# A change to a kernel

A Trainium2 kernel in Tile for eight cores. Each change is traced through the code before it is run; then its result is given, and at the end why.

## The inputs

From the reference program:

~~~python
kernel_name = 'mk_xattn_seq_d1_seqx_r2_9f31bb'
~~~

The reference program's inputs, by name, type and shape, before any split over the cores:

~~~text
x: bfloat16 [16, 512, 512]
ctx_1024: bfloat16 [16, 512, 512]
L0_xattn_wq: bfloat16 [512, 512]
L0_xattn_wk: bfloat16 [512, 512]
L0_xattn_wv: bfloat16 [512, 512]
L0_xattn_bq: bfloat16 [512]
L0_xattn_bk: bfloat16 [512]
L0_xattn_bv: bfloat16 [512]
L0_xattn_wo: bfloat16 [512, 512]
L0_xattn_bo: bfloat16 [512]
L0_xattn_ln1_g: bfloat16 [512]
L0_xattn_ln1_b: bfloat16 [512]
L0_xattn_ln2_g: bfloat16 [512]
L0_xattn_ln2_b: bfloat16 [512]
L0_xattn_w1: bfloat16 [512, 2048]
L0_xattn_b1: bfloat16 [2048]
L0_xattn_w2: bfloat16 [2048, 512]
L0_xattn_b2: bfloat16 [512]
~~~

## The kernel

This version passes the check below.

~~~python
from collections import deque
from contextlib import ExitStack
import ml_dtypes
import numpy as np
import concourse.bass as bass
import concourse.tile as tile
from concourse import mybir
from concourse.libnrt import PhysicalAddress, get_dma_mask_from_physical
from concourse.replica_groups import logical_to_physical_core_id
BF = mybir.dt.bfloat16
F32 = mybir.dt.float32
ACT = mybir.ActivationFunctionType
ALU = mybir.AluOpType
W = "L0_xattn_"
B, S, D, H, HD, FF = 2, 512, 512, 16, 32, 2048
NEG = -1e30
EPS = 1e-5
SCALE = 1.0 / 32.0 ** 0.5
SHIFT = 416.0
SUM_LO, SUM_HI = 1e-33, 1e36
def input_shard_spec():
    s = (("core_a", "core_b", "hbm"), None, None)
    return {"x": s, "ctx_1024": s}
def _tables():
    p = np.arange(128)
    t = np.zeros((128, 5 * 128 + 512), np.float32)
    t[:, 0:128] = np.eye(128)
    for r in range(4):
        for c in (128, 256):
            t[32 * r, c:c + 128] = -1.0
            t[32 * r + 27, c:c + 128] = SHIFT
        t[:, 384 + 32 * r + 27] = 1.0
        for i in range(26):
            d = p - 5 * i
            t[32 * r + 1 + i, 128:256] = np.where(d < 0, 0.0, 2.0 ** (25.0 * np.clip(d, 0, 5)))
            v = np.where((d >= 0) & (d < 5), -(2.0 ** (-25.0 * np.clip(d, 0, 4) - 10)), 0.0)
            t[:, 384 + 32 * r + 1 + i] = v
            t[32 * r + 1 + i, 512:640] = v
    t[:, 640:1152] = np.where(np.arange(512)[None, :] <= p[:, None] + 384, 0.0, NEG)
    return t.astype(ml_dtypes.bfloat16)
def _send_all(tc, every, mine, store):
    n = len(mine)
    with tc.collective(replica_groups=[list(range(8))], shared_outs=[e[:] for e in every], sems=n) as cc:
        for arm in tc.SwitchCoreId([mybir.EngineType.Pool, mybir.EngineType.SP], n=128):
            rank = arm.logical % 8
            base = arm.logical - rank
            dst = logical_to_physical_core_id(base, arm.node_id_4)
            pa = PhysicalAddress.from_phys(dst, node_id=arm.node_id_4)
            if rank == 0:
                cc.wait_entry_barrier(synchronizes=[e[:] for e in every])
                cnt = 0
                for r in range(1, 8):
                    src = logical_to_physical_core_id(base + r, arm.node_id_4)
                    cnt += get_dma_mask_from_physical(src, dst).bit_count()
                for i in range(n):
                    cc.wait_inc(cc.sems[i], cnt, acquire=[every[i][:]])
                    store(i)
            else:
                mask = get_dma_mask_from_physical(int(arm) % 128, dst)
                for i in range(n):
                    cc.remote_dma(every[i][:, rank - 1, :], mine[i][:], remote_sem=cc.sems[i],
                                  pid=pa.pnc, routing_id=pa.rid, dma_engine_mask=mask)
def kernel(tc, ins, outs):
    nc = tc.nc
    out = outs[0]
    x_in, c_in = ins["x"], ins["ctx_1024"]
    w = lambda n: ins[W + n]
    P = 128
    PE, ACTE, DVE = mybir.EngineType.PE, mybir.EngineType.Activation, mybir.EngineType.DVE
    POOL = mybir.EngineType.Pool
    with ExitStack() as st:
        def pool(name, bufs=1, **kw):
            return st.enter_context(tc.tile_pool(name=name, bufs=bufs, **kw))
        const = pool("const")
        work = pool("work", 2)
        ps_att = pool("ps_att", 3, space=bass.MemoryType.PSUM)
        ps_mm = pool("ps_mm", 2, space=bass.MemoryType.PSUM)
        PARTS = [(i, 0, D) for i in range(6)] + [(i, h * D // 2, D // 2) for i in (6, 7) for h in range(2)]
        mine = [const.tile([P, n], BF, name=f"mine{j}") for j, (_, _, n) in enumerate(PARTS)]
        x2 = [[const.tile([P, D], F32, name=f"x2_{b}_{t}") for t in range(4)] for b in range(B)]
        wo_t = const.tile([P, 4, D], BF, name="wo")
        w1_t = const.tile([P, 4, FF], BF, name="w1")
        w2_t = const.tile([P, 16, D], BF, name="w2")
        attn_st = st.enter_context(ExitStack())
        ap_ = attn_st.enter_context(tc.tile_pool(name="attn", bufs=1))
        raw_st = attn_st.enter_context(ExitStack())
        raw = raw_st.enter_context(tc.tile_pool(name="raw", bufs=1, side="right"))
        tok = lambda ap, b: ap[b].rearrange("(t p) d -> p t d", p=P)
        kxn = lambda ap: ap.rearrange("(k p) n -> p k n", p=P)
        ctxTs = [raw.tile([P, 4, S], BF, name=f"ctxT{b}") for b in range(B)]
        x_t = [(const, raw)[b].tile([P, 4, D], BF, name=f"xin{b}") for b in range(B)]
        wk_t, wq_t, wv_t = (raw.tile([P, 4, D], BF, name=n) for n in ("wk", "wq", "wv"))
        consts = const.tile([P, 5 * P + 512], BF, name="consts")
        vecs = [const.tile([n, P], BF, name=f"vecs{n}") for n in (16, 24)]
        bob = const.tile([P, D], BF, name="bob")
        b2b = const.tile([P, D], BF, name="b2b")
        tab = nc.inline_tensor(_tables(), name="attn_tables")
        for half, names in enumerate(((("ln1_g", 4), ("ln1_b", 4), ("bq", 4), ("bv", 4)),
                                      (("ln2_g", 4), ("ln2_b", 4), ("b1", 16)))):
            row = 0
            for n, r in names:
                nc.gpsimd.dma_start(out=vecs[half][row:row + r, :], in_=w(n).rearrange("(r p) -> r p", p=P))
                row += r
        half = lambda t, ap, h: nc.scalar.dma_start(out=t[0][:, 2 * h:2 * h + 2, :], in_=tok(ap, 0)[:, 2 * h:2 * h + 2, :])
        cols = lambda t, n, h, q=nc.sync: q.dma_start(out=t[:, :, 256 * h:256 * h + 256],
                                                      in_=kxn(w(n))[:, :, 256 * h:256 * h + 256])
        nc.sync.dma_start_transpose(out=ctxTs[0][:], in_=c_in[0])
        cols(wk_t, "wk", 0, nc.scalar)
        half(x_t, x_in, 0)
        cols(wk_t, "wk", 1, nc.scalar)
        half(x_t, x_in, 1)
        nc.sync.dma_start(out=consts[:, 0:P], in_=tab[:, 0:P])
        nc.sync.dma_start(out=wv_t[:], in_=kxn(w("wv")))
        cols(wq_t, "wq", 0)
        nc.sync.dma_start(out=consts[:, P:], in_=tab[:, P:])
        cols(wq_t, "wq", 1)
        nc.sync.dma_start(out=x_t[1][:], in_=tok(x_in, 1))
        nc.sync.dma_start_transpose(out=ctxTs[1][:], in_=c_in[1])
        nc.sync.dma_start(out=wo_t[:], in_=kxn(w("wo")))
        nc.sync.dma_start(out=bob[:], in_=w("bo")[:].partition_broadcast(P))
        nc.sync.dma_start(out=b2b[:], in_=w("b2")[:].partition_broadcast(P))
        nc.sync.dma_start(out=w1_t[:], in_=kxn(w("w1")))
        nc.sync.dma_start(out=w2_t[:], in_=kxn(w("w2")))
        ident, umask, negsel, vcols, vT = (consts[:, i * P:(i + 1) * P] for i in range(5))
        cmask = consts[:, 5 * P:5 * P + 512]
        mhalf = const.tile([P, 1], F32, name="mhalf")
        nc.gpsimd.memset(mhalf[:], -0.5)
        negc = const.tile([P, 1], F32, name="negc")
        nc.gpsimd.memset(negc[:], -SHIFT * SCALE)
        warm = const.tile([P, 1], F32, name="warm")
        nc.scalar.activation(out=warm[:], in_=negc[:], func=ACT.Exp)
        vt = [ap_.tile([P, 4, H, HD + 1], BF, name=f"v{b}") for b in range(B)]
        for b in range(B):
            nc.gpsimd.memset(vt[b][:, :, :, HD:HD + 1], 1.0)
        mx = [const.tile([P, P], BF, name=f"mx{i}") for i in range(2)]
        fb = attn_st.enter_context(tc.tile_pool(name="exact", bufs=1))
        mxs = fb.tile([P, 4, P], BF, name="mxs")
        vec = [const.tile([P, n], F32, name=f"vec{n}") for n in (16, 24)]
        V_G1, V_B1, V_BQ, V_BV, V_G2, V_B2, V_FF = 0, 4, 8, 12, 16, 20, 24
        vcol = lambda base, i: vec[base // 16][:, base % 16 + i:base % 16 + i + 1]
        recs_t = const.tile([P, 16, 8], F32, name="recs")
        recs = [recs_t[:, 8 * b:8 * b + 8, :] for b in range(B)]
        kTs = [ap_.tile([P, 4, S], BF, name=f"kT{b}") for b in range(B)]
        qTs = [ap_.tile([P, 4, S], BF, name=f"qT{b}") for b in range(B)]
        oTs = [const.tile([P, 4, S], BF, name=f"oT{b}") for b in range(B)]
        kT, qT, oT = ([[t[:, g, :] for g in range(4)] for t in ts] for ts in (kTs, qTs, oTs))
        def ln_stats(src):
            s6 = work.tile([P, 6], F32, name="s6", bufs=4)
            mv = work.tile([P, 2], F32, name="mv", bufs=4)
            nc.vector.bn_stats(out=s6[:], in_=src)
            nc.vector.bn_aggr(out=mv[:], in_=s6[:])
            rstd = work.tile([P, 1], F32, name="rstd", bufs=4)
            rsqrt(rstd[:], mv[:, 1:2])
            return mv[:], rstd[:]
        def rsqrt(dst, var):
            n = var.shape[-1]
            nc.gpsimd.tensor_scalar(out=dst, in0=var, scalar1=EPS, scalar2=None, op0=ALU.add)
            nc.gpsimd.tensor_tensor(out=dst, in0=dst, in1=mhalf[:].to_broadcast([P, n]) if n > 1 else mhalf[:], op=ALU.pow)
        def ln_apply(src, dst, stats, eng):
            mv, rstd = stats
            if eng is nc.vector:
                eng.tensor_scalar(out=dst, in0=src, scalar1=mv[:, 0:1], scalar2=rstd, op0=ALU.subtract, op1=ALU.mult)
                return
            nmr = work.tile([P, 1], F32, name="nmr", bufs=4)
            nc.gpsimd.tensor_scalar(out=nmr[:], in0=mv[:, 0:1], scalar1=rstd, scalar2=-1.0, op0=ALU.mult, op1=ALU.mult)
            affine(eng, dst, src, rstd, nmr[:])
        def att_bf():
            return ps_att.tile([P, 2048], BF, name="att")
        def transpose4(srcs, ps=None):
            ps = ps or ps_mm.tile([P, 1024], BF, name="mm")
            for t, s in enumerate(srcs):
                nc.tensor.transpose(ps[:, t * P:(t + 1) * P], s, ident)
            return ps[:, 0:len(srcs) * P]
        def affine(eng, dst, src, scale, bias):
            if eng is nc.scalar:
                nc.scalar.activation(out=dst, in_=src, func=ACT.Identity, scale=scale, bias=bias)
            else:
                eng.tensor_scalar(out=dst, in0=src, scalar1=scale, scalar2=bias, op0=ALU.mult, op1=ALU.add)
        def copy(eng, dst, src):
            if eng is nc.scalar:
                nc.scalar.copy(out=dst, in_=src)
            else:
                eng.tensor_copy(out=dst, in_=src)
        ctxT = [[ctxTs[b][:, c, :] for c in range(4)] for b in range(B)]
        xT = [[raw.tile([P, S], BF, name=f"xT{c}", bufs=2) for c in range(4)] for b in range(B)]
        ctxC = raw.tile([P, 4, S], BF, name="ctxC")
        cmean = raw.tile([P, 4], F32, name="cmean")
        def center_ctx1():
            nc.vector.tensor_reduce(out=cmean[:], in_=ctxTs[1][:, :, 0:P], axis=mybir.AxisListType.X, op=ALU.add)
            nc.gpsimd.tensor_scalar(out=cmean[:], in0=cmean[:], scalar1=-1.0 / P, scalar2=None, op0=ALU.mult)
            for c in range(4):
                nc.gpsimd.tensor_scalar(out=ctxC[:, c, :], in0=ctxTs[1][:, c, :], scalar1=1.0, scalar2=cmean[:, c:c + 1],
                                        op0=ALU.mult, op1=ALU.add)
        xr = raw.tile([P, 4, S], BF, name="xr")
        xn = [[raw.tile([P, D], BF, name=f"xn{t}", bufs=1) for t in range(4)] for b in range(B)]
        mv4, ve4 = ([work.tile([P, n], F32, name=f"{m}{b}", bufs=1) for b in range(B)]
                         for m, n in (("mv4", 8), ("ve4", 4)))
        def ln_x_stats(b, t):
            s6 = work.tile([P, 6], F32, name="s6", bufs=4)
            nc.vector.bn_stats(out=s6[:], in_=x_t[b][:, t, :])
            nc.vector.bn_aggr(out=mv4[b][:, 2 * t:2 * t + 2], in_=s6[:])
        def ln_x_scale(b, lo, hi):
            mv = mv4[b][:].rearrange("p (t s) -> p t s", s=2)
            rsqrt(ve4[b][:, lo:hi], mv[:, lo:hi, 1])
        def ln_x_apply(b, t, eng):
            ln_apply(x_t[b][:, t, :], xn[b][t][:], (mv4[b][:, 2 * t:2 * t + 2], ve4[b][:, t:t + 1]), eng)
        def ln_x1(t):
            ln_x_stats(1, t)
            ln_x_scale(1, t, t + 1)
            if t < 3:
                ln_x1_out(t, nc.gpsimd)
        def ln_x1_out(t, eng):
            ln_x_apply(1, t, eng)
            nc.sync.dma_start_transpose(out=xr[:, :, t * P:(t + 1) * P], in_=xn[1][t][:])
        def finish_x1(c, eng):
            affine(eng, xT[1][c][:], xr[:, c, :], vcol(V_G1, c), vcol(V_B1, c))
        def add_bo(b):
            for t in range(4):
                nc.gpsimd.tensor_tensor(out=x2[b][t][:], in0=x_t[b][:, t, :], in1=bob[:], op=ALU.add)
        def tr_x(b, c, eng, ps=None):
            ps = transpose4([xn[b][t][:, c * P:(c + 1) * P] for t in range(4)], ps)
            affine(eng, xT[b][c][:], ps, vcol(V_G1, c), vcol(V_B1, c))
        def att_bank():
            return ps_att.tile([P, 2, 512], F32, name="att")[:, 0, :]
        def gemm(lhs, rhs, n=4, ps=None):
            ps = ps or ps_mm.tile([P, 512], F32, name="mm")
            for k in range(n):
                nc.tensor.matmul(ps[:], lhsT=lhs(k), rhs=rhs(k), start=k == 0, stop=k == n - 1)
            return ps
        def proj_k(b, g, eng=nc.vector, ps=None):
            ps = gemm(lambda k: wk_t[:, k, g * P:(g + 1) * P], lambda k: ctxC[:, k, :] if b else ctxT[b][k], ps=ps)
            if b:
                copy(eng, kT[b][g], ps[:])
                return
            jk = work.tile([P, P], BF, name="jk")
            km = work.tile([P, 1], F32, name="km", bufs=4)
            nc.vector.tensor_scalar(out=jk[:], in0=ps[:, 0:P], scalar1=-1.0 / P, scalar2=0.0, op0=ALU.mult, op1=ALU.add,
                                    accum_out=km[:])
            eng.activation(out=kT[b][g], in_=ps[:], func=ACT.Identity, bias=km[:], scale=1.0)
        def proj_q(b, g, eng=nc.vector, ps=None):
            ps = gemm(lambda k: wq_t[:, k, g * P:(g + 1) * P], lambda k: xT[b][k][:], ps=ps)
            if eng is nc.scalar:
                eng.activation(out=qT[b][g], in_=ps[:], func=ACT.Identity, bias=vcol(V_BQ, g), scale=1.0)
            else:
                eng.tensor_scalar(out=qT[b][g], in0=ps[:], scalar1=vcol(V_BQ, g), scalar2=None, op0=ALU.add)
        def proj_v(b, t, eng=nc.vector, ps=None):
            ps = gemm(lambda k: ctxT[b][k][:, t * P:(t + 1) * P], lambda k: wv_t[:, k, :], ps=ps)
            copy(eng, vt[b][:, t, :, 0:HD], ps[:].rearrange("p (h e) -> p h e", h=H))
        rows = [slice(32 * r, 32 * r + 32) for r in range(4)]
        N_OF = [512, 384, 256, 128]
        def att_tiles():
            return [ps_att.tile([P, 2, 512], F32, name="att") for _ in range(2)]
        def scores(ps, off, k, q, kt):
            for r in range(4):
                nc.tensor.matmul(ps[r // 2][:, r % 2, off:off + N_OF[kt]], lhsT=k[rows[r], kt * P:(kt + 1) * P],
                                 rhs=q[rows[r], kt * P:S], start=True, stop=False)
        def first_scores(ps, off, b, g):
            for r in range(4):
                nc.tensor.matmul(ps[r // 2][:, r % 2, off:off + P], lhsT=qT[b][g][rows[r], 0:P],
                                 rhs=kT[b][g][rows[r], 0:P], start=True, stop=False)
            for r in range(4):
                nc.tensor.matmul(ps[r // 2][:, r % 2, off:off + P], lhsT=vT[rows[r], :], rhs=umask[rows[r], :],
                                 start=False, stop=True)
            for pr in range(2):
                nc.vector.tensor_reduce(out=mx[g % 2][:].rearrange("p (r c) -> p r c", r=4)[:, 2 * pr:2 * pr + 2, 0:1],
                                        in_=ps[pr][:, :, off:off + P], axis=mybir.AxisListType.X, op=ALU.max)
        def wall(ps, off, rhs, stop=True):
            for r in range(4):
                nc.tensor.matmul(ps[r // 2][:, r % 2, off:off + P], lhsT=umask[rows[r], :], rhs=rhs[rows[r], :],
                                 start=False, stop=stop)
        def expo(ps, n, name):
            pt = ap_.tile([P, 4, n], BF, name=name, bufs=2)
            exp_into(pt, ps, n)
            return pt
        def exp_into(pt, ps, n):
            for pr in range(2):
                nc.scalar.activation(out=pt[:, 2 * pr:2 * pr + 2, :], in_=ps[pr][:, :, 0:n], func=ACT.Exp,
                                     scale=SCALE, bias=negc[:])
        quads = [(b, g) for b in range(B) for g in range(4)]
        kq = lambda G: (kT[quads[G][0]][quads[G][1]], qT[quads[G][0]][quads[G][1]])
        pts = [[None] * 3 for _ in quads]
        mTs = [None] * 8
        osb = [None] * 8
        def max_T(G, ps=None):
            if ps is None:
                ps = ps_mm.tile([P, 1024], BF, name="mm")
                nc.tensor.transpose(ps[:, S:S + P], mx[G % 2][:], ident)
            mTs[G] = work.tile([P, P], BF, name="mT")
            nc.vector.tensor_copy(out=mTs[G][:], in_=ps[:, S:S + P])
        def sec_first(G):
            ps = att_tiles()
            first_scores(ps, 0, *quads[G])
        def sec_a(G):
            ps = att_tiles()
            scores(ps, 0, *kq(G), 0)
            wall(ps, 0, mTs[G])
            pts[G][0] = expo(ps, 512, "ptA")
        def sec_b(G):
            ps = att_tiles()
            scores(ps, 0, *kq(G), 1)
            wall(ps, 0, vT)
            if G + 1 < 8:
                first_scores(ps, 384, *quads[G + 1])
            pts[G][1] = expo(ps, 384, "ptB")
        def sec_c(G):
            ps = att_tiles()
            scores(ps, 0, *kq(G), 2)
            wall(ps, 0, vT)
            scores(ps, 256, *kq(G), 3)
            wall(ps, 256, vT)
            pts[G][2] = expo(ps, 384, "ptC")
        def pt_block(p, r, qt, kt):
            if kt < 2:
                return p[kt][:, r, (qt - kt) * P:(qt - kt + 1) * P]
            return p[2][:, r, (qt - 2) * P:(qt - 1) * P] if kt == 2 else p[2][:, r, 256:384]
        def pv(v, p, ob, half, rec, ps=None):
            ps = ps or ps_mm.tile([P, 2, 4, HD + 1], F32, name="mm")
            for q2 in range(2):
                qt = 2 * half + q2
                for r in range(4):
                    for kt in range(qt + 1):
                        nc.tensor.matmul(ps[:, q2, r, :], lhsT=pt_block(p, r, qt, kt), rhs=v(kt, r),
                                         start=kt == 0, stop=kt == qt)
            pv_ = ps[:].rearrange("p a b e -> p (a b) e")
            nc.vector.reciprocal(out=rec, in_=pv_[:, :, HD])
            nc.vector.tensor_tensor(out=ob[:, 2 * half:2 * half + 2, :].rearrange("p a (h e) -> p (a h) e", h=4),
                                    in0=pv_[:, :, 0:HD], in1=rec.unsqueeze(2).to_broadcast([P, 8, HD]), op=ALU.mult)
        def do_pv(G, half, ps=None):
            b, g = quads[G]
            if half == 0:
                osb[G] = ap_.tile([P, 4, P], BF, name="osb", bufs=2)
            pv(lambda kt, r: vt[b][:, kt, 4 * g + r, :], pts[G], osb[G], half, recs[b][:, 2 * g + half, :], ps)
        def out_T(dst, bias, ob, ps=None):
            ps = transpose4([ob[:, t, :] for t in range(4)], ps)
            nc.vector.tensor_scalar(out=dst, in0=ps, scalar1=bias, scalar2=None, op0=ALU.add)
        def do_out_T(G, nxt=None):
            b, g = quads[G]
            ps = att_bf() if nxt is None else ps_mm.tile([P, 1024], BF, name="mm")
            for t in range(4):
                nc.tensor.transpose(ps[:, t * P:(t + 1) * P], osb[G][:, t, :], ident)
            if nxt is not None:
                nc.tensor.transpose(ps[:, S:S + P], mx[nxt % 2][:], ident)
                max_T(nxt, ps)
            nc.vector.tensor_scalar(out=oT[b][g], in0=ps[:, 0:S], scalar1=vcol(V_BV, g), scalar2=None, op0=ALU.add)
        def exact_quad(b, g):
            kx = fb.tile([P, S], BF, name="kx")
            qx = fb.tile([P, S], BF, name="qx")
            vx = fb.tile([P, 4, 4, HD + 1], BF, name="vx")
            bx = fb.tile([P, 1], F32, name="bx")
            ox = fb.tile([P, S], BF, name="ox")
            nc.vector.tensor_copy(out=kx[:], in_=kTs[b][:, bass.ds(g, 1), :].rearrange("p a s -> p (a s)"))
            nc.vector.tensor_copy(out=qx[:], in_=qTs[b][:, bass.ds(g, 1), :].rearrange("p a s -> p (a s)"))
            nc.vector.tensor_copy(out=vx[:], in_=vt[b][:, :, bass.ds(4 * g, 4), :])
            nc.vector.tensor_copy(out=bx[:], in_=vec[0][:, bass.ds(V_BV + g, 1)])
            for qt in range(4):
                n = (qt + 1) * P
                ps = att_tiles()
                for r in range(4):
                    nc.tensor.matmul(ps[r // 2][:, r % 2, 0:n], lhsT=qx[rows[r], qt * P:(qt + 1) * P],
                                     rhs=kx[rows[r], 0:n], start=True, stop=True)
                for r in range(4):
                    jl = fb.tile([P, 512], BF, name="jl")
                    nc.vector.tensor_tensor_reduce(
                        out=jl[:, 0:n], in0=ps[r // 2][:, r % 2, 0:n], in1=cmask[:, 384 - qt * P:384 - qt * P + n],
                        scale=1.0, scalar=-3e38, op0=ALU.add, op1=ALU.max, accum_out=mxs[:, qt, 32 * r:32 * r + 1])
            mT = fb.tile([P, S], BF, name="mTs")
            nc.vector.tensor_copy(out=mT[:], in_=transpose4([mxs[:, t, :] for t in range(4)], att_bf()))
            p = []
            for kts in ((0,), (1,), (2, 3)):
                ps = att_tiles()
                off = 0
                for kt in kts:
                    scores(ps, off, kx, qx, kt)
                    wall(ps, off, mT[:, kt * P:(kt + 1) * P], stop=kt == 3)
                    if kt < 3:
                        for r in range(4):
                            nc.tensor.matmul(ps[r // 2][:, r % 2, off + P:off + N_OF[kt]], lhsT=negsel[rows[r], :],
                                             rhs=mT[rows[r], (kt + 1) * P:S], start=False, stop=True)
                    off += N_OF[kt]
                pt = fb.tile([P, 4, off], BF, name=f"px{kts[0]}")
                exp_into(pt, ps, off)
                p.append(pt)
            ob = fb.tile([P, 4, P], BF, name="obx")
            for half in range(2):
                rec = fb.tile([P, 8], F32, name="recx")
                pv(lambda kt, r: vx[:, kt, r, :], p, ob, half, rec[:],
                   ps_att.tile([P, 2, 4, HD + 1], F32, name="att"))
            out_T(ox[:], bx[:], ob, att_bf())
            nc.vector.tensor_copy(out=oTs[b][:, bass.ds(g, 1), :].rearrange("p a s -> p (a s)"), in_=ox[:])
        def flag():
            r = recs_t[:].rearrange("p a b -> p (a b)")
            t1 = work.tile([P, 128], F32, name="t1", bufs=1)
            t2 = work.tile([P, 128], F32, name="t2", bufs=1)
            bad = work.tile([P, 1], F32, name="bad", bufs=1)
            nc.vector.tensor_scalar(out=t1[:], in0=r, scalar1=1.0 / SUM_HI, scalar2=None, op0=ALU.is_lt)
            nc.vector.scalar_tensor_tensor(out=t2[:], in0=r, scalar=1.0 / SUM_LO, in1=t1[:], op0=ALU.is_gt, op1=ALU.add,
                                           accum_out=bad[:])
            return bad
        def flag_sum(bad):
            fl = work.tile([1, 1], mybir.dt.int32, name="fl")
            total = work.tile([1, 1], F32, name="total")
            nc.gpsimd.tensor_reduce(out=total[:], in_=bad[:], axis=mybir.AxisListType.C, op=ALU.add)
            nc.gpsimd.tensor_copy(fl[:], total[:])
            return fl
        def fallback(fl):
            v = nc.values_load(fl[0:1, 0:1], min_val=0, max_val=128 * 128)
            with tc.If(v != 0, preferred_fallthrough_block=False, name="exact"):
                for b in range(B):
                    with tc.For_i(0, 4, 1) as g:
                        exact_quad(b, g)
                add_bo(0)
                for t in range(4):
                    out_proj(0, t)
                    ln2_stats(0, t)
                    ln2_apply(0, t, nc.vector)
                for c in range(4):
                    tr_h(0, c, nc.vector)
                for c in range(4):
                    add_b2(0, c)
                for f in range(16):
                    ffn1(0, f)
                for t in range(2):
                    for p in range(4):
                        ffn2(0, t, p)
        hT = [[const.tile([P, S], BF, name=f"hT{c}", bufs=1) for c in range(4)] for b in range(B)]
        hn = [None, None]
        stats = {}
        def ln2_stats(b, t):
            stats[b, t] = ln_stats(x2[b][t][:])
        def ln2_apply(b, t, eng):
            ln_apply(x2[b][t][:], hn[b][t][:], stats[b, t], eng)
        def out_proj(b, t):
            if t == 0:
                hn[b] = [work.tile([P, D], BF, name="h", bufs=4) for _ in range(4)]
            ps = gemm(lambda g: oTs[b][:, g, t * P:(t + 1) * P], lambda g: wo_t[:, g, :], ps=att_bank() if b else None)
            nc.vector.tensor_tensor(out=x2[b][t][:], in0=ps[:], in1=x2[b][t][:], op=ALU.add)
        def tr_h(b, c, eng, ps=None):
            ps = transpose4([hn[b][t][:, c * P:(c + 1) * P] for t in range(4)], ps)
            affine(eng, hT[b][c][:], ps, vcol(V_G2, c), vcol(V_B2, c))
        def add_b2(b, c):
            nc.gpsimd.tensor_tensor(out=x2[b][c][:], in0=x2[b][c][:], in1=b2b[:], op=ALU.add)
        gts = [[None] * 16 for _ in range(B)]
        def ffn1(b, f):
            ps = gemm(lambda c: w1_t[:, c, f * P:(f + 1) * P], lambda c: hT[b][c][:], ps=att_bank() if f % 2 else None)
            gf = gts[b][f] or late.tile([P, S], BF, name="gf", bufs=20)
            nc.scalar.activation(out=gf[:], in_=ps[:], func=ACT.Gelu, bias=vcol(V_FF, f), scale=1.0)
            gts[b][f] = gf
        acc = {}
        def ffn2(b, t, part):
            if part == 0:
                acc[b, t] = ps_mm.tile([P, 512], F32, name="mm")
            ps = acc[b, t]
            for f in range(4 * part, 4 * part + 4):
                nc.tensor.matmul(ps[:], lhsT=gts[b][f][:, t * P:(t + 1) * P], rhs=w2_t[:, f, :],
                                 start=f == 0, stop=f == 15)
            if part == 3:
                nc.vector.tensor_tensor(out=mine[b * 4 + t][:], in0=ps[:], in1=x2[b][t][:], op=ALU.add)
        UNITS = {"k": proj_k, "q": proj_q, "v": proj_v, "o": out_proj, "s": ln2_stats}
        second = deque((0, t, p) for t in range(4) for p in range(4))
        def run(units):
            for u in units.split():
                if u == "f":
                    ffn2(*second.popleft())
                else:
                    UNITS[u[0]](int(u[1]), int(u[2]))
        with tc.manual_schedule(engines={PE, ACTE, DVE, POOL}):
            def load_vec(h, n, vps=None):
                vps = vps or ps_mm.tile([P, 1024], BF, name="mm")
                nc.tensor.transpose(vps[:, 0:n], vecs[h][:], ident[0:n, 0:n])
                nc.vector.tensor_copy(out=vec[h][:], in_=vps[:, 0:n])
            dz = const.tile([P, 512], BF, name="dz")
            nc.vector.memset(dz[:], 0.0)
            def keep_warm(n):
                dps = ps_mm.tile([P, 512], F32, name="mm")
                for _ in range(n):
                    nc.tensor.matmul(dps[:], lhsT=dz[:, 0:P], rhs=dz[:], start=True, stop=True)
            keep_warm(12)
            ln_x_stats(0, 0)
            ln_x_stats(0, 1)
            ln_x_scale(0, 0, 2)
            proj_k(0, 0, nc.scalar)
            ln_x_stats(0, 2)
            proj_k(0, 1, nc.scalar, att_bank())
            ln_x_stats(0, 3)
            ln_x_scale(0, 2, 4)
            proj_k(0, 2, nc.scalar, att_bank())
            ln_x_apply(0, 0, nc.vector)
            ln_x_apply(0, 1, nc.vector)
            proj_k(0, 3, nc.scalar)
            ln_x_apply(0, 2, nc.vector)
            ln_x_apply(0, 3, nc.vector)
            proj_v(0, 0, nc.scalar, att_bank())
            proj_v(0, 1, nc.scalar)
            load_vec(0, 16, att_bf())
            for c in range(4):
                tr_x(0, c, nc.scalar if c % 2 else nc.vector, att_bf())
            load_vec(1, 24)
            for t in mx:
                nc.gpsimd.tensor_copy(t[:], vcols)
            proj_v(0, 2, nc.scalar)
            proj_q(0, 0)
            proj_v(0, 3, nc.scalar)
            sec_first(0)
            proj_q(0, 1, nc.scalar)
            max_T(0)
            for q in range(4):
                nc.gpsimd.tensor_copy(mxs[:, q, :], vcols)
            def part_a(G, units, after=""):
                sec_a(G)
                run(units)
                if G:
                    do_pv(G - 1, 1)
                run(after)
            def part_b(G, units, after=""):
                sec_b(G)
                run(units)
                if G == 6:
                    keep_warm(4)
                if G:
                    do_out_T(G - 1, G + 1 if G < 7 else None)
                else:
                    max_T(1)
                run(after)
            def part_c(G, units, after=""):
                sec_c(G)
                run(units)
                do_pv(G, 0)
                run(after)
            part_a(0, "q02")
            part_b(0, "v10")
            center_ctx1()
            part_c(0, "q03")
            ln_x1(0)
            part_a(1, "v11")
            ln_x1(1)
            part_b(1, "v12")
            ln_x1(2)
            part_c(1, "k10")
            ln_x1(3)
            part_a(2, "k11")
            ln_x1_out(3, nc.vector)
            finish_x1(2, nc.gpsimd)
            finish_x1(3, nc.gpsimd)
            add_bo(0)
            part_b(2, "k12")
            part_c(2, "")
            finish_x1(0, nc.vector)
            finish_x1(1, nc.vector)
            part_a(3, "q10")
            part_b(3, "q11")
            part_c(3, "v13")
            part_a(4, "k13")
            part_b(4, "q12")
            add_bo(1)
            part_c(4, "o00 o01")
            part_a(5, "o02", "s00")
            ln2_apply(0, 0, nc.gpsimd)
            part_b(5, "o03", "s01")
            ln2_apply(0, 1, nc.gpsimd)
            part_c(5, "q13", "s02")
            ln2_apply(0, 2, nc.gpsimd)
            part_a(6, "s03")
            part_b(6, "")
            ln2_apply(0, 3, nc.vector)
            part_c(6, "")
            raw_st.close()
            late = st.enter_context(tc.tile_pool(name="late", bufs=1, side="right", reuse_waits="tile"))
            for c in range(4):
                tr_h(0, c, nc.scalar if c > 1 else nc.vector, att_bf() if c in (1, 2) else None)
            do_pv(6, 1, ps_att.tile([P, 2, 4, HD + 1], F32, name="att"))
            for c in range(4):
                add_b2(0, c)
            for f in range(16):
                ffn1(0, f)
            sec_a(7)
            run("f f f")
            part_b(7, "f f")
            part_c(7, "f")
            do_pv(7, 1, ps_att.tile([P, 2, 4, HD + 1], F32, name="att"))
            fl = flag_sum(flag())
            run("f")
            do_out_T(7)
            run("f")
            fallback(fl)
            run("o10 s10 o11 s11")
            ln2_apply(1, 0, nc.scalar)
            run("f o12 s12")
            ln2_apply(1, 1, nc.scalar)
            run("f o13 s13")
            ln2_apply(1, 2, nc.scalar)
            ln2_apply(1, 3, nc.vector)
            run("f f f f f")
            for c in range(4):
                tr_h(1, c, nc.scalar if c % 2 else nc.vector, att_bf() if c < 3 else None)
            run("f")
            assert not second
            attn_st.close()
            land = st.enter_context(tc.tile_pool(name="land", bufs=1, reuse_waits="tile"))
            every = [land.tile([P, 7, n], BF, name=f"every{j}") for j, (_, _, n) in enumerate(PARTS)]
            for c in range(4):
                add_b2(1, c)
            for f in range(16):
                ffn1(1, f)
            for t in range(2):
                for p in range(4):
                    ffn2(1, t, p)
            for j in range(6, 10):
                i, lo, n = PARTS[j]
                t = i - 4
                ps = ps_mm.tile([P, 512], F32, name="mm")
                for f in range(16):
                    nc.tensor.matmul(ps[:, 0:n], lhsT=gts[1][f][:, t * P:(t + 1) * P], rhs=w2_t[:, f, lo:lo + n],
                                     start=f == 0, stop=f == 15)
                nc.vector.tensor_tensor(out=mine[j][:], in0=ps[:, 0:n], in1=x2[1][t][:, lo:lo + n], op=ALU.add)
        ov = out.rearrange("(r b) (t p) d -> b t p r d", b=B, p=P)
        def store(j):
            i, lo, n = PARTS[j]
            o = ov[i // 4, i % 4][:, :, lo:lo + n]
            nc.sync.dma_start(out=o[:, 0:1, :], in_=mine[j][:].unsqueeze(1))
            nc.sync.dma_start(out=o[:, 1:8, :], in_=every[j][:])
        _send_all(tc, every, mine, store)
~~~

## The check

Each version is built for the chip and then run in the instruction-level simulator with its race detector on. The run must end, and the outputs must be finite and agree with the reference within bounds. A version can fail by a data race, a semaphore race, a deadlock, NaN or inf, wrong values, a read of memory that it has not written, or a refusal by the build. The simulator fills memory that was never written with NaN and refuses most reads of bytes that still belong to an earlier tile. Tile gives a tile its slot at its first write; tiles of one tag take their slots in the order in which the code first writes them, while other ready work may be reordered; a deadlock over slots is found when the kernel is built.

## Change 1, to the kernel above

~~~diff
--- before.py
+++ after.py
@@ -77,7 +77,8 @@
         ps_mm = pool("ps_mm", 2, space=bass.MemoryType.PSUM)
         PARTS = [(i, 0, D) for i in range(6)] + [(i, h * D // 2, D // 2) for i in (6, 7) for h in range(2)]
         mine = [const.tile([P, n], BF, name=f"mine{j}") for j, (_, _, n) in enumerate(PARTS)]
-        x2 = [[const.tile([P, D], F32, name=f"x2_{b}_{t}") for t in range(4)] for b in range(B)]
+        x2_0 = const.tile([P, 4, D], F32, name="x2_0")
+        x2 = [[x2_0[:, t, :] for t in range(4)], [const.tile([P, D], F32, name=f"x2_1_{t}") for t in range(4)]]
         wo_t = const.tile([P, 4, D], BF, name="wo")
         w1_t = const.tile([P, 4, FF], BF, name="w1")
         w2_t = const.tile([P, 16, D], BF, name="w2")
@@ -129,7 +130,8 @@
         nc.gpsimd.memset(negc[:], -SHIFT * SCALE)
         warm = const.tile([P, 1], F32, name="warm")
         nc.scalar.activation(out=warm[:], in_=negc[:], func=ACT.Exp)
-        vt = [ap_.tile([P, 4, H, HD + 1], BF, name=f"v{b}") for b in range(B)]
+        vts = ap_.tile([P, B, 4, H, HD + 1], BF, name="v")
+        vt = [vts[:, b] for b in range(B)]
         for b in range(B):
             nc.gpsimd.memset(vt[b][:, :, :, HD:HD + 1], 1.0)
         mx = [const.tile([P, P], BF, name=f"mx{i}") for i in range(2)]
@@ -140,10 +142,8 @@
         vcol = lambda base, i: vec[base // 16][:, base % 16 + i:base % 16 + i + 1]
         recs_t = const.tile([P, 16, 8], F32, name="recs")
         recs = [recs_t[:, 8 * b:8 * b + 8, :] for b in range(B)]
-        kTs = [ap_.tile([P, 4, S], BF, name=f"kT{b}") for b in range(B)]
-        qTs = [ap_.tile([P, 4, S], BF, name=f"qT{b}") for b in range(B)]
-        oTs = [const.tile([P, 4, S], BF, name=f"oT{b}") for b in range(B)]
-        kT, qT, oT = ([[t[:, g, :] for g in range(4)] for t in ts] for ts in (kTs, qTs, oTs))
+        kTs, qTs, oTs = (p.tile([P, 4 * B, S], BF, name=n) for p, n in ((ap_, "kT"), (ap_, "qT"), (const, "oT")))
+        kT, qT, oT = ([[t[:, 4 * b + g, :] for g in range(4)] for b in range(B)] for t in (kTs, qTs, oTs))
         def ln_stats(src):
             s6 = work.tile([P, 6], F32, name="s6", bufs=4)
             mv = work.tile([P, 2], F32, name="mv", bufs=4)
@@ -348,9 +348,9 @@
             vx = fb.tile([P, 4, 4, HD + 1], BF, name="vx")
             bx = fb.tile([P, 1], F32, name="bx")
             ox = fb.tile([P, S], BF, name="ox")
-            nc.vector.tensor_copy(out=kx[:], in_=kTs[b][:, bass.ds(g, 1), :].rearrange("p a s -> p (a s)"))
-            nc.vector.tensor_copy(out=qx[:], in_=qTs[b][:, bass.ds(g, 1), :].rearrange("p a s -> p (a s)"))
-            nc.vector.tensor_copy(out=vx[:], in_=vt[b][:, :, bass.ds(4 * g, 4), :])
+            nc.vector.tensor_copy(out=kx[:], in_=kTs[:, bass.ds(4 * b + g, 1), :].rearrange("p a s -> p (a s)"))
+            nc.vector.tensor_copy(out=qx[:], in_=qTs[:, bass.ds(4 * b + g, 1), :].rearrange("p a s -> p (a s)"))
+            nc.vector.tensor_copy(out=vx[:], in_=vts[:, bass.ds(b, 1), :, bass.ds(4 * g, 4), :].rearrange("p b t h e -> p (b t) h e"))
             nc.vector.tensor_copy(out=bx[:], in_=vec[0][:, bass.ds(V_BV + g, 1)])
             for qt in range(4):
                 n = (qt + 1) * P
@@ -381,12 +381,23 @@
                 exp_into(pt, ps, off)
                 p.append(pt)
             ob = fb.tile([P, 4, P], BF, name="obx")
-            for half in range(2):
-                rec = fb.tile([P, 8], F32, name="recx")
-                pv(lambda kt, r: vx[:, kt, r, :], p, ob, half, rec[:],
-                   ps_att.tile([P, 2, 4, HD + 1], F32, name="att"))
+            with tc.For_i(0, 4, 1) as r:
+                pr = [fb.tile([P, 1, t.shape[2]], BF, name=f"pr{i}") for i, t in enumerate(p)]
+                vr = fb.tile([P, 4, HD + 1], BF, name="vr")
+                for i in range(3):
+                    nc.vector.tensor_copy(out=pr[i][:], in_=p[i][:, bass.ds(r, 1), :])
+                nc.vector.tensor_copy(out=vr[:], in_=vx[:, :, bass.ds(r, 1), :].rearrange("p t h e -> p (t h) e"))
+                ps = ps_att.tile([P, 4, HD + 1], F32, name="att")
+                for qt in range(4):
+                    for kt in range(qt + 1):
+                        nc.tensor.matmul(ps[:, qt, :], lhsT=pt_block(pr, 0, qt, kt), rhs=vr[:, kt, :],
+                                         start=kt == 0, stop=kt == qt)
+                rec = fb.tile([P, 4], F32, name="recx")
+                nc.vector.reciprocal(out=rec[:], in_=ps[:, :, HD])
+                nc.vector.tensor_tensor(out=ob[:, :, bass.ds(r * HD, HD)], in0=ps[:, :, 0:HD],
+                                        in1=rec[:].unsqueeze(2).to_broadcast([P, 4, HD]), op=ALU.mult)
             out_T(ox[:], bx[:], ob, att_bf())
-            nc.vector.tensor_copy(out=oTs[b][:, bass.ds(g, 1), :].rearrange("p a s -> p (a s)"), in_=ox[:])
+            nc.vector.tensor_copy(out=oTs[:, bass.ds(4 * b + g, 1), :].rearrange("p a s -> p (a s)"), in_=ox[:])
         def flag():
             r = recs_t[:].rearrange("p a b -> p (a b)")
             t1 = work.tile([P, 128], F32, name="t1", bufs=1)
@@ -405,24 +416,48 @@
         def fallback(fl):
             v = nc.values_load(fl[0:1, 0:1], min_val=0, max_val=128 * 128)
             with tc.If(v != 0, preferred_fallthrough_block=False, name="exact"):
-                for b in range(B):
+                with tc.For_i(0, B, 1) as b:
                     with tc.For_i(0, 4, 1) as g:
                         exact_quad(b, g)
-                add_bo(0)
-                for t in range(4):
-                    out_proj(0, t)
-                    ln2_stats(0, t)
-                    ln2_apply(0, t, nc.vector)
-                for c in range(4):
-                    tr_h(0, c, nc.vector)
-                for c in range(4):
-                    add_b2(0, c)
-                for f in range(16):
-                    ffn1(0, f)
+                with tc.For_i(0, 4, 1) as t:
+                    exact_proj(t)
+                accx = [fb.tile([P, D], F32, name=f"accx{t}") for t in range(2)]
                 for t in range(2):
-                    for p in range(4):
-                        ffn2(0, t, p)
-        hT = [[const.tile([P, S], BF, name=f"hT{c}", bufs=1) for c in range(4)] for b in range(B)]
+                    nc.vector.tensor_copy(out=accx[t][:], in_=x2[0][t])
+                with tc.For_i(0, 16, 1) as f:
+                    exact_ffn(f, accx)
+                for t in range(2):
+                    nc.vector.tensor_copy(out=mine[t][:], in_=accx[t][:])
+        def exact_proj(t):
+            flat = lambda ap: ap.rearrange("p a s -> p (a s)")
+            od = fb.tile([P, 4, P], BF, name="od")
+            xf = fb.tile([P, D], F32, name="xf")
+            hx = fb.tile([P, D], BF, name="hx")
+            nc.vector.tensor_copy(out=od[:], in_=oTs[:, 0:4, bass.ds(t * P, P)])
+            nc.vector.tensor_tensor(out=xf[:], in0=flat(x_t[0][:, bass.ds(t, 1), :]), in1=bob[:], op=ALU.add)
+            ps = gemm(lambda g: od[:, g, :], lambda g: wo_t[:, g, :], ps=att_bank())
+            nc.vector.tensor_tensor(out=xf[:], in0=ps[:], in1=xf[:], op=ALU.add)
+            ln_apply(xf[:], hx[:], ln_stats(xf[:]), nc.vector)
+            nc.vector.tensor_tensor(out=flat(x2_0[:, bass.ds(t, 1), :]), in0=xf[:], in1=b2b[:], op=ALU.add)
+            ps = transpose4([hx[:, c * P:(c + 1) * P] for c in range(4)], att_bf())
+            for c in range(4):
+                affine(nc.vector, hT_0[:, c, bass.ds(t * P, P)], ps[:, c * P:(c + 1) * P], vcol(V_G2, c), vcol(V_B2, c))
+        def exact_ffn(f, accx):
+            w1f = fb.tile([P, 4, P], BF, name="w1f")
+            w2f = fb.tile([P, 1, D], BF, name="w2f")
+            gx = fb.tile([P, S], BF, name="gx")
+            fx = fb.tile([P, 1], F32, name="fx")
+            nc.vector.tensor_copy(out=w1f[:], in_=w1_t[:, :, bass.ds(f * P, P)])
+            nc.vector.tensor_copy(out=w2f[:], in_=w2_t[:, bass.ds(f, 1), :])
+            nc.vector.tensor_copy(out=fx[:], in_=vec[1][:, bass.ds(V_FF % 16 + f, 1)])
+            ps = gemm(lambda c: w1f[:, c, :], lambda c: hT[0][c], ps=att_bank())
+            nc.scalar.activation(out=gx[:], in_=ps[:], func=ACT.Gelu, bias=fx[:], scale=1.0)
+            nc.vector.tensor_copy(out=gts_0[:, bass.ds(f, 1), :].rearrange("p a s -> p (a s)"), in_=gx[:])
+            for t in range(2):
+                ps = gemm(lambda k: gx[:, t * P:(t + 1) * P], lambda k: w2f[:, 0, :], n=1, ps=att_bank())
+                nc.vector.tensor_tensor(out=accx[t][:], in0=ps[:], in1=accx[t][:], op=ALU.add)
+        hT_0 = const.tile([P, 4, S], BF, name="hT_0")
+        hT = [[hT_0[:, c, :] for c in range(4)], [const.tile([P, S], BF, name=f"hT{c}", bufs=1) for c in range(4)]]
         hn = [None, None]
         stats = {}
         def ln2_stats(b, t):
@@ -432,7 +467,7 @@
         def out_proj(b, t):
             if t == 0:
                 hn[b] = [work.tile([P, D], BF, name="h", bufs=4) for _ in range(4)]
-            ps = gemm(lambda g: oTs[b][:, g, t * P:(t + 1) * P], lambda g: wo_t[:, g, :], ps=att_bank() if b else None)
+            ps = gemm(lambda g: oT[b][g][:, t * P:(t + 1) * P], lambda g: wo_t[:, g, :], ps=att_bank() if b else None)
             nc.vector.tensor_tensor(out=x2[b][t][:], in0=ps[:], in1=x2[b][t][:], op=ALU.add)
         def tr_h(b, c, eng, ps=None):
             ps = transpose4([hn[b][t][:, c * P:(c + 1) * P] for t in range(4)], ps)
@@ -442,8 +477,8 @@
         gts = [[None] * 16 for _ in range(B)]
         def ffn1(b, f):
             ps = gemm(lambda c: w1_t[:, c, f * P:(f + 1) * P], lambda c: hT[b][c][:], ps=att_bank() if f % 2 else None)
-            gf = gts[b][f] or late.tile([P, S], BF, name="gf", bufs=20)
-            nc.scalar.activation(out=gf[:], in_=ps[:], func=ACT.Gelu, bias=vcol(V_FF, f), scale=1.0)
+            gf = late.tile([P, S], BF, name="gf", bufs=16)[:] if b else gts_0[:, f, :]
+            nc.scalar.activation(out=gf, in_=ps[:], func=ACT.Gelu, bias=vcol(V_FF, f), scale=1.0)
             gts[b][f] = gf
         acc = {}
         def ffn2(b, t, part):
@@ -565,6 +600,7 @@
             part_c(6, "")
             raw_st.close()
             late = st.enter_context(tc.tile_pool(name="late", bufs=1, side="right", reuse_waits="tile"))
+            gts_0 = late.tile([P, 16, S], BF, name="gts_0")
             for c in range(4):
                 tr_h(0, c, nc.scalar if c > 1 else nc.vector, att_bf() if c in (1, 2) else None)
             do_pv(6, 1, ps_att.tile([P, 2, 4, HD + 1], F32, name="att"))
~~~

### Trace

1. The diff, hunk by hunk.
 - `x2[0]` becomes four views of one tile `x2_0`, of the same bytes; `x2[1]` stays four tiles.
 - `v0`/`v1` become one tile `vts` with views `vt[b]`.
 - `kTs`, `qTs`, `oTs` become single tiles `[P, 8, S]`, with index `4 * b + g`.
 - `exact_quad` reads through `4 * b + g`. Its PV part becomes a loop over `r` with new `fb` tags `pr0..pr2` and `vr`, and one `att` PSUM tile per trip.
 - `fallback` becomes runtime loops, with `accx0`, `accx1`, `exact_proj` (`od`, `xf`, `hx`) and `exact_ffn` (`w1f`, `w2f`, `gx`, `fx`), all in `fb`.
 - `hT[0]` becomes views of `hT_0`; `out_proj` reads `oT[b][g]`.
 - `gf` goes from 20 buffers to 16 for batch 1, and batch 0 uses `gts_0`, allocated in `late`.

2. Views. `x2_0[:, t, :]` is `[P, 512]` fp32, and `x2[b][t][:]` slices it again with the same shape. `kT[1][0]` is row 4 of `kTs`; `kT[1][3]` is row 7, the last of 8. `oT[b][g][:, t * P:(t + 1) * P]` is the old `oTs[b][:, g, ...]`. These indices close.

3. Dynamic indices. At b=1, g=3, `bass.ds(4 * b + g, 1)` is row 7. The `vts` slice is `[P,1,4,4,33]`; merging `(b t)` gives `[P,4,4,33]`, the shape of `vx`. `V_FF % 16 + f` is 8+f, up to 23, inside `vec24`, whose first eight columns hold the ln2 gain and bias. These are in bounds.

4. The new PV loop. For r=0, `pr[i]` copies head 0 of each probability tile and `vr` copies `vx[:, :, 0, :]` as `[P,4,33]`. `pt_block(pr, 0, qt, kt)` at qt=3, kt=3 takes `p[2][:, 0, 256:384]`, the last third of the 384 columns. Output `ps` is 4·33·4 = 528 bytes, inside one bank. Do four groups in one bank disturb each other? Each group finishes before the next `start`; the Trainium skill says a `first_mm` clears bits and not data, so completed columns stay. Column `HD` receives the ones column's sum, and `ob` columns 32r..32r+31 are filled for r=0..3, all 128. The values close.

5. `exact_proj`. `x_t[0] + bob`, plus the projection, feeds LN; then `x2_0[t]` gets `xf + b2b`. The old path did `add_bo`, `out_proj`, LN, then `add_b2`, so the result is equal. The four transposes at fixed t give columns c, written to `hT_0[:, c, t*P:...]`. TensorE writes PSUM and VectorE reads one PSUM input, which is legal.

6. `exact_ffn`. For f=0, `w1f` is the first 128 columns of `w1_t` for each k, `gx` is Gelu, and `gts_0` row 0 is refreshed. Two single-matmul groups add to `accx[0]` and `accx[1]`. At f=15 the last row is done, then `mine[0]` and `mine[1]` are written. Are t=2 and t=3 left stale? Eight `f` units run before `fallback` (3+2+1+1+1), which cover t=0 and t=1 only. Later units read the refreshed `gts_0` and `x2_0`. This closes.

7. First writers and order of names. `gts_0` is bound right after `late` is opened, before the first `ffn1` and before `fallback`. In the normal run all 16 rows are written by the ScalarE activation before `ffn2` reads them. With 16 `gf` buffers and 16 batch-1 tiles, no `gf` slot needs reuse.

8. Space on the right side. Old `raw` is ctxT 8192, xin1 4096, three weights 12288, xT 8192, ctxC 4096, cmean 32, xr 4096, xn 4096: 45088 bytes. New `late` is 16384 + 16384 = 32768, below what `raw` gave up.

9. Space on the left side, per partition.
 - `const`: mine 8192, x2 16384, wo 4096, w1 16384, w2 16384, xin0 4096, consts 2304, vecs 512, bob and b2b 2048, three columns 96, mx 512, vec 160, recs 512, oT 8192, dz 1024, hT 8192. Sum 89088.
 - `work`: h 4096, t1 and t2 1024, jk 512, mT 512, small ones 928. Sum 7072.
 - `attn`: v 8448, kT 8192, qT 8192, ptA 8192, ptB 6144, ptC 6144, osb 2048. Sum 47360.
 - Old `exact`: mxs, kx, qx, ox, jl, mTs, obx 7168; vx 1056; bx and recx 64; px 4096+3072+3072. Sum 18528.

 Before the change, with `raw` open: 89088+7072+47360+18528+45088 = 207136. The Trainium skill's SBUF page gives about 208 KiB usable, 212992 bytes, so 5856 bytes were free.

10. Growth of `exact`: accx 4096, od 1024, xf 2048, hx 1024, w1f 1024, w2f 1024, gx 1024, fx 32, pr 1024+768+768, vr 264 padded to 288. Sum 14144. The new `exact` is 32672, and the total with `raw` is 221280, which is 8288 bytes over.

11. Do `exact` and `raw` have to coexist? `fb` is entered while `raw` is open, and `mxs` is written by the `mxs[:, q, :]` copies before `raw_st.close()`. The other new `fb` tiles are first written in `fallback`, after `raw` is closed. If extents were taken only as tiles are written, the later total would be 143520+32672+32768 = 208960, which fits by 4032. Evidence for whole-pool extents: `const` is opened beneath `attn`, yet `dz` and the `hT` tiles are asked for after `attn` and `exact` are opened, so the lower pool's extent has to be set from all its tags. By the same accounting `exact` holds 32672 bytes while `raw` holds 45088. The builder's allocation code is not printed, so this remains the main uncertainty.

12. Remaining places. `ob` is first written inside the inner loop and read after it by `out_T`; four trips fill all of it. After attention closes, `land` is 7·8192 = 57344, so 89088+7072+57344+32768 = 186272, which fits. PSUM tags keep 3·2 + 2 banks, eight in all.

13. Weighing. The arithmetic, indices and first writes of the new path close. The space does not: with pools held at full extent, SBUF needs 221280 bytes against about 208 KiB while `raw` and `exact` are both open. That would be met at the build, before any instruction runs. The forecast is a refusal for lack of space; a pass would need the scratch of `exact` to be placed only after `raw` closes.

Verdict before the run: the build refuses it (chance of passing: 36 in 100).

### Result

The version was refused by the build.

~~~text
ValueError: Not enough space for pool "exact" with 31.90625 kb per partition, max_allocated=0 in MemoryType.SB. There was 23.65625 kb per partition left
Pool allocated at kernel.py:166
~~~

## Trying a fix

Steps 10 and 11 found it: pool `exact` asks 31.90625 kb, step 10's 32672 bytes, while `raw` is open; 23.65625 kb, 24224 bytes, is left. With `exact` opened while `raw` is open, a repair must save 8448 bytes. Later phases can take `exact_quad`'s finished slots by name, without a new pool over `raw`.

~~~diff
--- before.py
+++ after.py
@@ -422,5 +422,5 @@
                 with tc.For_i(0, 4, 1) as t:
                     exact_proj(t)
-                accx = [fb.tile([P, D], F32, name=f"accx{t}") for t in range(2)]
+                accx = [fb.tile([P, D], F32, name=f"px{t + 1}") for t in range(2)]
                 for t in range(2):
                     nc.vector.tensor_copy(out=accx[t][:], in_=x2[0][t])
@@ -431,7 +431,7 @@
         def exact_proj(t):
             flat = lambda ap: ap.rearrange("p a s -> p (a s)")
-            od = fb.tile([P, 4, P], BF, name="od")
-            xf = fb.tile([P, D], F32, name="xf")
-            hx = fb.tile([P, D], BF, name="hx")
+            od = fb.tile([P, 4, P], BF, name="qx")
+            xf = fb.tile([P, D], F32, name="px0")
+            hx = fb.tile([P, D], BF, name="kx")
             nc.vector.tensor_copy(out=od[:], in_=oTs[:, 0:4, bass.ds(t * P, P)])
             nc.vector.tensor_tensor(out=xf[:], in0=flat(x_t[0][:, bass.ds(t, 1), :]), in1=bob[:], op=ALU.add)
@@ -444,7 +444,7 @@
                 affine(nc.vector, hT_0[:, c, bass.ds(t * P, P)], ps[:, c * P:(c + 1) * P], vcol(V_G2, c), vcol(V_B2, c))
         def exact_ffn(f, accx):
-            w1f = fb.tile([P, 4, P], BF, name="w1f")
-            w2f = fb.tile([P, 1, D], BF, name="w2f")
-            gx = fb.tile([P, S], BF, name="gx")
+            w1f = fb.tile([P, 4, P], BF, name="jl")
+            w2f = fb.tile([P, 1, D], BF, name="mTs")
+            gx = fb.tile([P, S], BF, name="ox")
             fx = fb.tile([P, 1], F32, name="fx")
             nc.vector.tensor_copy(out=w1f[:], in_=w1_t[:, :, bass.ds(f * P, P)])
~~~

Eight tiles stop adding slots, 11264 bytes in all, so `exact` needs 21408 bytes against 24224. No slot grows, and no two tiles of one name are live together: `accx` holds `px1` and `px2` while `exact_ffn` uses `jl`, `mTs` and `ox`. The new risk is sharing slots across loops. A hidden one is `ob`, first written inside the loop over `r` and read after it. Both leave a pass likely but open. Chance of passing: 72 in 100.

The patched version passed the check.

The pass confirms that `exact` fits beside `raw`, and that the build accepts the shared names and `ob`; the patched version was not run on a chip. The patch cures the fault for the check by really shrinking the pool to 21408 bytes, 2816 below the room left. It gives up separate slots for eight tiles, and names that describe them. The patch edits only `name=` arguments, and the pool shrinks because tiles of one name share a slot. It is not printed that the check entered the `tc.If`, so the pass does not show that the shared slots give right values when the fallback runs.

## Why change 1 failed

The rule comes from the message: a pool is charged with all its tags where it is opened, beside every pool open there, however late its tiles are first written. Before the change the scratch of 18528 bytes fitted beside `raw`. The change also adds `hT_0` to `const`, 4096 bytes beside the tags `hT0` to `hT3`. Without it `exact` would still be 4352 bytes short.

On a chip. The build refuses this version, so no program exists and nothing reaches a chip.

The trace in hindsight. Steps 9 to 11 decided it, and step 10's size and growth of `exact` hold.

Step 10's "8288 bytes over" is false: the shortage is 32672 − 24224 = 8448. Step 9's "5856 bytes were free" before the change is false as well. It counts `hT` at 8192, but there both batches shared the tags `hT0` to `hT3` with `bufs=1`, which is 4096 bytes, so its total of 207136 should be 203040. By the message's figure the room was 24224 + 4096 − 18528 = 9792. Step 11's "fits by 4032" becomes 3872. With the change applied, the tile sums leave 160 bytes more than the message does. Those bytes lie in the exact limit or in a reservation that is not printed.

Step 11 left open whether a pool is charged whole or as tiles are written; the refusal settles that for `exact`. Step 13's "a pass would need the scratch of `exact` to be placed only after `raw` closes" is false: the patched version passed with the pool opened in its old place, because later phases share slots.

To carry over. When tiles are added to a pool, count each of its tags at its largest tile times its buffers, however late the tiles are first written. Then total all open pools where that pool is opened and wherever another pool is opened while it is open: `hT_0` in `const` took room from `exact`, which is opened later. A tile that takes the name of a finished one adds nothing if it is no larger.
